# A change to a kernel

A Trainium2 kernel in raw Bass. Each change is traced through the code before it is run; then its result is given, and at the end why.

## The inputs

From the reference program:

~~~python
kernel_name = 'mk_decoder_preln_d4_seqx_r8_040d6f'
~~~

The reference program's inputs, by name, type and shape:

~~~text
x: float32 [8, 128, 128]
ctx_1024: float32 [8, 128, 128]
mask_BxS2_bf1: bool [8, 128]
L0_attn_ln_w: float32 [128]
L0_attn_ln_b: float32 [128]
L0_attn_W_in: float32 [128, 512]
L0_attn_conv_w: float32 [256, 1, 4]
L0_attn_conv_b: float32 [256]
L0_attn_W_xproj: float32 [256, 136]
L0_attn_W_dt: float32 [8, 256]
L0_attn_b_dt: float32 [256]
L0_attn_A_log: float32 [256, 64]
L0_attn_D: float32 [256]
L0_attn_W_out: float32 [256, 128]
L0_xattn_W_q: float32 [128, 128]
L0_xattn_W_kv: float32 [128, 256]
L0_xattn_W_c: float32 [128, 128]
L0_ffn_gate_weight: float32 [8, 128]
L0_ffn_w_gate: float32 [8, 64, 128]
L0_ffn_w_up: float32 [8, 64, 128]
L0_ffn_w_down: float32 [8, 128, 64]
L0_ffn_ws_gate: float32 [128, 128]
L0_ffn_ws_up: float32 [128, 128]
L0_ffn_ws_down: float32 [128, 128]
L1_attn_qkv_w: float32 [384, 128]
L1_attn_qkv_b: float32 [384]
L1_attn_proj_w: float32 [128, 128]
L1_attn_proj_b: float32 [128]
L1_attn_rel_pos_emb: float32 [255, 128]
L1_xattn_W: float32 [128, 256]
L1_xattn_b: float32 [128]
L1_ffn_Wg: float32 [128, 16]
L1_ffn_bg: float32 [16]
L1_ffn_bias: float32 [16]
L1_ffn_W1: float32 [16, 128, 256]
L1_ffn_b1: float32 [16, 256]
L1_ffn_W2: float32 [16, 256, 128]
L1_ffn_b2: float32 [16, 128]
L2_attn_wq: float32 [128, 128]
L2_attn_wk: float32 [128, 32]
L2_attn_wv: float32 [128, 32]
L2_attn_wo: float32 [128, 128]
L2_xattn_w_sim: float32 [384]
L2_xattn_b_sim: float32 [1]
L2_xattn_W_qv: float32 [512, 128]
L2_xattn_b_qv: float32 [128]
L2_ffn_ln1_w: float32 [128]
L2_ffn_ln1_b: float32 [128]
L2_ffn_ln2_w: float32 [128]
L2_ffn_ln2_b: float32 [128]
L2_ffn_Wqkv: float32 [128, 384]
L2_ffn_bqkv: float32 [384]
L2_ffn_Wo: float32 [128, 128]
L2_ffn_bo: float32 [128]
L2_ffn_gate_W: float32 [128, 8]
L2_ffn_fc1_w: float32 [8, 512, 128]
L2_ffn_fc1_b: float32 [8, 512]
L2_ffn_fc2_w: float32 [8, 128, 512]
L2_ffn_fc2_b: float32 [8, 128]
L3_attn_W_attn: float32 [128, 256]
L3_attn_b_attn: float32 [256]
L3_attn_W_k2: float32 [128, 128]
L3_attn_b_k2: float32 [128]
L3_attn_W_proj: float32 [128, 128]
L3_attn_b_proj: float32 [128]
L3_xattn_Wq: float32 [128, 128]
L3_xattn_bq: float32 [128]
L3_xattn_Wk: float32 [128, 128]
L3_xattn_bk: float32 [128]
L3_xattn_Wv: float32 [128, 128]
L3_xattn_bv: float32 [128]
L3_xattn_Wo: float32 [128, 128]
L3_xattn_bo: float32 [128]
L3_ffn_shared_up: float32 [512, 128]
L3_ffn_shared_gate: float32 [512, 128]
L3_ffn_shared_down: float32 [128, 512]
L3_ffn_routed_up: float32 [7, 512, 128]
L3_ffn_routed_gate: float32 [7, 512, 128]
L3_ffn_routed_down: float32 [7, 128, 512]
L3_ffn_router_w: float32 [7, 128]
~~~

## The kernel

This version passes the check below. Parts that the changes do not touch are left out, as marked.

~~~python
from contextlib import ExitStack
import numpy as np
import concourse.bass as bass
from concourse import mybir
F32 = mybir.dt.float32
BF16 = mybir.dt.bfloat16
U8 = mybir.dt.uint8
U32 = mybir.dt.uint32
I32 = mybir.dt.int32
ACT = mybir.ActivationFunctionType
ALU = mybir.AluOpType
AX = mybir.AxisListType
B, S, D = 8, 128, 128
# ... lines 14 to 29 left out
        self.sem, self.n, self.i, self.k = sem, 0, None, 0
# ... lines 31 to 47 left out
        self.sem, self.n, self.base = sem, 0, 0
# ... lines 49 to 51 left out
    def at(self, n):
        return self.base + n
class Ring:
    def __init__(self, sem, depth, spare=0):
        self.sem, self.depth, self.spare = sem, depth, spare
# ... lines 57 to 62 left out
    table, at = {}, 0
# ... lines 64 to 93 left out
class Model:
    def __init__(self, nc, ctx, dram):
# ... lines 96 to 132 left out
        self.normed, self.turned = sem("normed"), sem("turned")
# ... lines 134 to 151 left out
        self.sb, self.sem = sb, sem
# ... lines 153 to 167 left out
        at, n = ROWS_AT[name]
# ... lines 169 to 214 left out
class Norm:
# ... lines 216 to 224 left out
    def emit(self, block, complete=None):
# ... lines 226 to 228 left out
        def copy_turned(engine, half):
# ... lines 230 to 235 left out
            elif weight is None:
# ... lines 237 to 240 left out
        def _(dve):
# ... lines 242 to 258 left out
            dve.wait_ge(m.turned, 2 * n + 1)
# ... lines 260 to 267 left out
        def _(pe):
            pe.wait_ge(m.stats_ready, 2 * n + 1)
            keep_awake(nc, m, ps[:, HALF:], 8)
            for b in range(B):
                pe.wait_ge(m.normed, n * B + b + 1)
                t = nc.tensor.transpose(ps[:, b * S:(b + 1) * S], dst[:, b, :], m.w("ident"))
                if b % 4 == 3:
                    t.then_inc(m.turned, 1)
# ... lines 276 to 278 left out
        def _(act):
            act.wait_ge(m.turned, 2 * n + 2)
# ... lines 281 to 331 left out
        self.bank = {(0, 0): PT[0], (1, 0): PT[1], (0, 1): PO, (1, 1): back, (2, 0): scores[2], (2, 1): scores[3]}
# ... lines 333 to 339 left out
    def at(self, j, half):
        return self.order.index((j, half)) + 1
# ... lines 342 to 377 left out
        self.nc.scalar.activation(self.out(j, half), self.flat(self.bank[j, half]), ACT.Identity, bias=self.parts[j][3]
                                  ).then_inc(self.ready.sem, self.ready.by(1))
# ... lines 380 to 392 left out
        self.nc.vector.tensor_copy(m.V[:, :, :, 0:DH], m.XN[:].rearrange("p b (h d) -> p b h d", h=H)
                                   ).then_inc(self.values_ready.sem, self.values_ready.by(2))
    def set_spare(self):
        m = self.m
        for at, value in ((slice(DH, DH + 1), 1.0), (slice(DH + 1, None), 0.0)):
            self.nc.gpsimd.memset(m.V[:, :, :, at], value).then_inc(self.spare_set.sem, self.spare_set.by(1))
    def wait_ready(self, engine, j, half):
        if self.turn and (j, half) == (0, 0):
            engine.wait_ge(self.queries_added.sem, self.queries_added.at(1))
        else:
            engine.wait_ge(self.ready.sem, self.ready.at(self.ready_order.index((j, half)) + 1))
    def wait_values(self, pe, half):
        pe.wait_ge(self.values_ready.sem, self.values_ready.at(half + 1))
        if self.fresh and half == 0:
            pe.wait_ge(self.spare_set.sem, self.spare_set.at(2))
class Output:
    def __init__(self, nc, m, weight, bias_row=None, bias_times=1.0, target=None, norm=None):
        self.nc, self.m, self.weight, self.bias_row, self.bias_times = nc, m, weight, bias_row, bias_times
        self.Y = m.X if target is None else target
        self.norm = norm or (m.X, m.XN)
    def enter(self, call, ctx, sb, scores, PT):
        m = self.m
        self.OT = sb("OT", [D, T])
        self.turned_bank, self.sum_bank = scores[0:2], scores[2:4]
        self.turned, self.copied, self.projected = m.tally("o_turned"), m.tally("o_copied"), m.tally("o_projected")
        self.stage = Norm(self.nc, m, ctx, *self.norm, ps=PT[:].rearrange("p k j s -> p (k j s)"))
    def turn(self, b):
        t = self.nc.tensor.transpose(self.turned_bank[b // 4][:, b % 4, :], self.m.O[:, b, :], self.m.w("ident"))
        if b in (3, 6, 7):
            t.then_inc(self.turned.sem, self.turned.by(1))
    def copy(self, act, k):
        first, last = ((0, 4), (4, 7), (7, 8))[k]
        act.wait_ge(self.turned.sem, self.turned.at(k + 1))
        in_ = self.turned_bank[first // 4][:, first % 4:first % 4 + last - first, :]
        out = self.OT[:, first * S:last * S].rearrange("p (b s) -> p b s", s=S)
        self.nc.scalar.activation(out, in_, ACT.Copy).then_inc(self.copied.sem, self.copied.by(1))
    def project(self, b):
        t = self.nc.tensor.matmul(self.sum_bank[b // 4][:, b % 4, :], self.OT[:, b * S:(b + 1) * S], self.weight,
                                  start=True, stop=True)
        if b % 4 == 3:
            t.then_inc(self.projected.sem, self.projected.by(1))
    def wait_copied(self, pe, k):
        pe.wait_ge(self.copied.sem, self.copied.at(k + 1))
    def add_bias(self):
        self.m.dve_steps.inc(self.nc.vector.scalar_tensor_tensor(
            out=self.Y[:], in0=bcast_mid(self.bias_row, B), scalar=self.bias_times, in1=self.Y[:], op0=ALU.mult,
            op1=ALU.add))
    def add(self, dve, half):
        dve.wait_ge(self.projected.sem, self.projected.at(half + 1))
        if half == 0:
            dve.wait_ge(self.m.dve_steps.sem, self.m.dve_steps.n)
        bs = slice(4 * half, 4 * half + 4)
        return self.m.dve_steps.sem, self.m.dve_steps.inc(
            self.nc.vector.tensor_tensor(self.Y[:, bs, :], self.Y[:, bs, :], self.sum_bank[half], ALU.add))
def attend(nc, m, QT, KT, O, bias, beside=None, inputs=None, output=None, mixed=None):
    call = m.n_attn
    m.n_attn += 1
    U0, B0 = call * B * NG, call * B
    UNITS = B * NG
    with ExitStack() as ctx:
        sb = lambda name, shape, dt=F32: ctx.enter_context(nc.sbuf_tensor(f"{name}_a{call}", shape, dt))
        ps = lambda name, shape: ctx.enter_context(nc.psum_tensor(f"{name}{call}", shape, F32))
        KH = [sb(f"KH{i}", [D, HG, S]) for i in range(2)]
        shifted = [sb(f"shifted{i}", [S, HG, S]) for i in range(4)]
        PTs = [sb(f"PTs{i}", [S, HG, S]) for i in range(4)]
        POs = [sb(f"POs{i}", [128, NG, S]) for i in range(2)]
        nmax, rsum = sb("nmax", [S, 4, HG]), sb("rsum", [S, 2, H])
        score_banks = [ps(f"scores{i}_", [S, HG, S]) for i in range(4)]
        scores = [bank[:] for bank in score_banks]
        PTw = ps("PT", [S, 2, HG, S])
        PT = [PTw[:, i, :, :] for i in range(2)]
        PO_bank, back_bank = ps("PO", [128, NG, S]), ps("back", [S, NG, 128])
        PO, back = PO_bank[:], back_bank[:]
        if inputs is not None:
            inputs.enter(call, sb, scores, PT, PO, back)
        if output is not None:
            output.enter(call, ctx, sb, scores, PTw)
        block = ctx.enter_context(nc.Block())
        ident = m.w("ident")
        turned = inputs is not None and inputs.turn
# ... lines 473 to 480 stand in the diff
                    inputs.wait_ready(pool, 1, b // 4)
                nc.gpsimd.tensor_tensor(KH[b % 2][:], bcast_mid(KT[:, b * S:(b + 1) * S], HG),
                                        bcast_last(m.w("head_mask"), S), ALU.mult).then_inc(m.kh_ready, 1)
            if turned:
                inputs.add(pool, 1, 0)
            mask_keys(0)
            if inputs is not None and inputs.fresh:
                inputs.set_spare()
# ... lines 489 to 496 stand in the diff
            def add_bias(u):
                if u >= 4:
                    pe.wait_ge(m.exped, U0 + u - 3)
                elif u >= 2 and inputs is not None:
                    if inputs.v_source is not None:
                        pe.wait_ge(inputs.values_ready.sem, inputs.values_ready.at(u - 1))
                    else:
                        inputs.wait_ready(pe, 2, u - 2)
                for k, (w, x) in enumerate(bias(u % NG, u // NG)):
                    nc.tensor.matmul(scores[u % 4], w, x, start=(k == 0), stop=False)
            def score(u):
                g, b = u % NG, u // NG
                rows = slice(32 * g, 32 * g + 32)
                if g == 0:
                    pe.wait_ge(m.kh_ready, B0 + b + 1)
                    if inputs is not None and b % 4 == 0:
                        inputs.wait_ready(pe, 0, b // 4)
                nc.tensor.matmul(scores[u % 4], QT[rows, b * S:(b + 1) * S], KH[b % 2][rows, :, :], start=False,
                                 stop=True).then_inc(m.scored, 1)
            def turn(u):
                pe.wait_ge(m.exped, U0 + u + 1)
                if u >= 2:
                    pe.wait_ge(m.pt_copied, U0 + u - 1)
                elif turned:
                    pe.wait_ge(inputs.taken.sem, inputs.taken.at(inputs.at(0, 1)))
                for j in range(HG):
                    t = nc.tensor.transpose(PT[u % 2][:, j, :], shifted[u % 4][:, j, :], ident)
                t.then_inc(m.p_turned, 1)
            def weigh(u):
                g, b = u % NG, u // NG
                pe.wait_ge(m.pt_copied, U0 + u + 1)
                if g == 0 and b >= 1:
                    pe.wait_ge(m.po_copied, B0 + b)
                if g == 0 and inputs is not None:
                    if b == 0 and turned:
                        pe.wait_ge(inputs.taken.sem, inputs.taken.at(inputs.at(1, 1)))
                    elif b == 0:
                        inputs.wait_ready(pe, 0, 1)
                    if b % 4 == 0:
                        inputs.wait_values(pe, b // 4)
                for j in range(HG):
                    t = nc.tensor.matmul(PO[32 * j:32 * j + 32, g, :], m.V[:, b, g * HG + j, :], PTs[u % 4][:, j, :],
                                         start=True, stop=True)
                t.then_inc(m.weighed, 1)
            def turn_back(b):
                pe.wait_ge(m.po_copied, B0 + b + 1)
                if b >= 1:
                    pe.wait_ge(m.out_done, B0 + b)
                elif inputs is not None and not turned:
                    inputs.wait_ready(pe, 1, 1)
                for g in range(NG):
                    t = nc.tensor.transpose(back[:, g, :], POs[b % 2][:, g, :], ident)
                t.then_inc(m.turned_back, 1)
            if inputs is not None:
                for j, half in inputs.early:
                    inputs.product(pe, j, half)
                if inputs.v_source is not None:
                    for half in range(2):
                        inputs.values(half)
            for u in (0, 1):
                add_bias(u)
            if turned:
                inputs.product(pe, 0, 1)
            for u in (0, 1):
                score(u)
            for u in (2, 3):
                add_bias(u)
            for u in (2, 3):
                score(u)
            if inputs is not None and not turned:
                inputs.product(pe, 0, 1)
            for u in range(0, UNITS, 2):
                turn(u)
                turn(u + 1)
                if u + 4 < UNITS:
                    add_bias(u + 4)
                    add_bias(u + 5)
                if u == 0 and inputs is not None:
                    inputs.product(pe, 1, 1)
                if u % NG == 2 and u >= NG:
# ... lines 577 to 606 left out
        def _(dve):
# ... lines 608 to 631 left out
            if turned:
# ... lines 633 to 636 left out
            elif inputs is not None and inputs.v_bias is not None:
# ... lines 638 to 641 left out
            for u in range(0, UNITS, 2):
                copy(u)
                copy(u + 1)
                if u == 0 and turned:
# ... lines 646 to 655 left out
        def _(act):
# ... lines 657 to 670 left out
            if inputs is not None and not turned:
# ... lines 672 to 676 left out
            for u in range(0, UNITS, 2):
                exp(u)
                exp(u + 1)
                if u in (0, 2) and inputs is not None and not turned:
# ... lines 681 to 698 left out
        py = ctx.enter_context(nc.psum_tensor(f"tail_y{n}", [S, B, D], F32))
# ... lines 700 to 735 left out
        py = ctx.enter_context(nc.psum_tensor(f"sum_y{m.n_proj}", [S, B, D], F32))
# ... lines 737 to 958 left out
def scan_block(nc, m, u, gate, delta, du, A_pairs, D_order, B2, C2, Cz, du_stored, spread):
# ... lines 960 to 962 left out
    with ExitStack() as ctx:
# ... lines 964 to 971 left out
        py = decay[2][:].rearrange("p s i t -> p (s i) t")
# ... lines 973 to 984 left out
        table_summed, table_turned, table_copied, table_stored = (
            m.sem(f"table_{n}") for n in ("summed", "turned", "copied", "stored"))
        gated, widened, loaded_first = m.sem("mamba_gated"), m.sem("mask_widened"), m.sem("loaded_first")
# ... lines 988 to 1029 left out
        def _(pe):
# ... lines 1031 to 1088 left out
            for p in range(TILES // 2 + 5):
# ... lines 1090 to 1098 left out
                if p == TILES // 2 + 3:
                    pe.wait_ge(gated, 2)
# ... lines 1101 to 1103 left out
                if p == TILES // 2 + 4:
                    pe.wait_ge(gated, 4)
# ... lines 1106 to 1118 left out
            pe.wait_ge(gated, 5)
# ... lines 1120 to 1163 left out
        def gate_at(dve, c, first, end):
            at = slice(first * S, end * S)
            dve.wait_ge(y_copied, IC * (end - 1) + c + 1)
            nc.vector.tensor_tensor(du[:, c, at], du[:, c, at], gate[:, c, at], ALU.mult).then_inc(gated, 1)
# ... lines 1168 to 1199 left out
class Route:
# ... lines 1201 to 1211 left out
    def emit(self, block):
# ... lines 1213 to 1217 left out
        def _(dve):
# ... lines 1219 to 1224 left out
            elif kind == "softmax_all":
# ... lines 1226 to 1282 left out
        def _(act):
# ... lines 1284 to 1286 left out
            elif kind == "softmax_all":
# ... lines 1288 to 1293 left out
def sparse_stage(nc, m, layer, routed, FC, kind, func, weights, source, rows=(), b2=None, gated=False, last=False,
# ... lines 1295 to 1300 left out
    F = FC * 128
    down = 2 * F if gated else F
    WIDTH = down + F + (0 if gated else FC)
    UPS, HIDS, LAG = (2, 3, 1) if gated else (3, 4, 2)
    TURNS = 2 if gated else 1
    XTS = 3
    BESIDE = 2 * FC if gated else 0
# ... lines 1308 to 1310 left out
    with ExitStack() as ctx:
        sb = lambda name, shape, dt=F32: ctx.enter_context(nc.sbuf_tensor(f"{name}_s{call}", shape, dt))
        bank = lambda name: ctx.enter_context(nc.psum_tensor(f"{name}_s{call}", [128, HALF], F32))
        sem = lambda name: m.tally(name)
# ... lines 1315 to 1323 left out
        hid = [sb(f"hid{i}", [128, FC, 128]) for i in range(HIDS)]
# ... lines 1325 to 1327 left out
        G = [bank(f"G{i}") for i in range(UPS)]
        turned_ps = [bank(f"turned{i}") for i in range(TURNS)]
        Y = [bank(f"Y{i}") for i in range(2)]
        if gated:
# ... lines 1332 to 1334 left out
            shared_hid = [m.pos_bias[:].rearrange("p (c x) s -> p c (x s)", c=FC), sb("shared_hid", [128, FC, HALF])[:]]
            shared_loaded, shared_down = sem("shared_loaded"), sem("shared_down")
# ... lines 1337 to 1340 left out
        begun = sem("begun")
# ... lines 1342 to 1345 left out
        scattered, last_scattered = sem("scattered"), sem("last_scattered")
# ... lines 1347 to 1349 left out
        turned, turned_copied, up_done, acted, hid_ready = (
            sem(n) for n in ("turned", "turned_copied", "up_done", "acted", "hid_ready"))
# ... lines 1352 to 1354 left out
        hidden = hid_ready if gated else acted
# ... lines 1356 to 1362 left out
            residual_added = sem("residual_added")
            @block.gpsimd
            def _(pool):
                nc.gpsimd.tensor_tensor(m.X[:], m.X[:], residual[:], ALU.add).then_inc(residual_added.sem, residual_added.by(1))
        route.emit(block)
        @block.sync
        def _(sp):
            def fetch(j):
                e = sp.value_load(expert_i[0:1, j:j + 1], min_val=0, max_val=E - 1)
                if j >= DEEP:
                    sp.wait_ge(downed.sem, downed.at(j - DEEP + 1))
                sp.dma_start(W[j % DEEP], weights[bass.ds(e, 1)].squeeze(0)).then_inc(w_loaded[j % DEEP].sem, w_loaded[j % DEEP].by(16))
            if gated:
                sp.dma_start(shared[:], weights[E]).then_inc(shared_loaded.sem, shared_loaded.by(16))
            sp.wait_ge(listed.sem, listed.at(1))
            for j in range(min(DEEP, NB)):
                fetch(j)
            sp.wait_ge(scattered.sem, scattered.at(16 * 12))
            sp.wait_ge(last_scattered.sem, last_scattered.at(16 * 4))
            for q, js in enumerate(GROUPS):
                rows = slots[js[0] * 128:(js[-1] + 1) * 128, :].rearrange("(j p) d -> p j d", p=128)
                sp.dma_start(xs[:, js[0]:js[-1] + 1, :], rows).then_inc(slots_loaded[q].sem, slots_loaded[q].by(16))
            for j in range(DEEP, NB):
                fetch(j)
            sp.wait_ge(returned.sem, returned.at(16 * NB))
            for half in range(2):
                for k in range(2):
                    rows = m.dram["results"][k * T + half * HALF:k * T + (half + 1) * HALF, :]
                    sp.dma_start(back[:, k, halves[half], :], rows.rearrange("(b t) d -> t b d", t=S)
                                 ).then_inc(brought[half].sem, brought[half].by(16))
            if last:
                for half in range(2):
                    sp.wait_ge(combined.sem, combined.at(half + 1))
                    sp.dma_start(m.dram["out"][:, halves[half], :], m.X[:, halves[half], :]).then_inc(m.stored, 16)
        @block.gpsimd
        def _(pool):
            nc.gpsimd.tensor_copy(rows_out[:, :, :, D].bitcast(I32), m.w("numbers").rearrange("p (k b) -> p k b", k=2)
                                  ).then_inc(numbered.sem, numbered.by(1))
            pool.wait_ge(m.slots_set, 48)
            pool.wait_ge(numbered.sem, numbered.at(1))
            pool.wait_ge(copied_out.sem, copied_out.at(2))
            pool.wait_ge(weight_set.sem, weight_set.at(1))
            pool.wait_ge(placed.sem, placed.at(1))
            for b in range(B):
                for k in range(2):
                    g = k * B + b
                    done = scattered if b < 6 else last_scattered
                    nc.gpsimd.indirect_dma_start(slots, bass.IndirectOffsetOnAxis(ap=slot_i[:, g:g + 1], axis=0),
                                                 rows_out[:, k, b, :], None).then_inc(done.sem, done.by(16))
            for j in range(NB):
                pool.wait_ge(y_weighed.sem, y_weighed.at(j + 1))
                number = xs[:, j, D:D + 1].bitcast(I32)
                nc.gpsimd.indirect_dma_start(results, bass.IndirectOffsetOnAxis(ap=number, axis=0), xs[:, j, 0:D], None
                                             ).then_inc(returned.sem, returned.by(16))
        @block.tensor
        def _(pe):
            def turn(q):
                pe.wait_ge(slots_loaded[q].sem, slots_loaded[q].at(16))
                if q >= TURNS:
                    pe.wait_ge(turned_copied.sem, turned_copied.at(q - TURNS + 1))
                for j in GROUPS[q]:
                    t = nc.tensor.transpose(turned_ps[q % TURNS][:, j % 4 * 128:(j % 4 + 1) * 128], xs[:, j, 0:D],
                                            m.w("ident"))
                t.then_inc(turned.sem, turned.by(1))
            def up(j):
                u = BESIDE + j
                pe.wait_ge(w_loaded[j % DEEP].sem, w_loaded[j % DEEP].at(16 * (j // DEEP + 1)))
                pe.wait_ge(turned_copied.sem, turned_copied.at(j // 4 + 1))
                if u >= UPS:
                    pe.wait_ge(hidden.sem, hidden.at(u - UPS + 1))
                x = XT[j // 4 % XTS][:, j % 4 * 128:(j % 4 + 1) * 128]
                for fc in range(FC):
                    at = slice(fc * 128, (fc + 1) * 128)
                    t = nc.tensor.matmul(G[u % UPS][:, at], W[j % DEEP][:, at], x, start=True, stop=True)
                for fc in range(FC if gated else 0):
                    at = slice(fc * 128, (fc + 1) * 128)
                    t = nc.tensor.matmul(U[u % UPS][:, at], W[j % DEEP][:, F + fc * 128:F + (fc + 1) * 128], x,
                                         start=True, stop=True)
                t.then_inc(up_done.sem, up_done.by(1))
            def to_down(j):
# ... lines 1443 to 1448 stand in the diff
                                         start=(fc == 0), stop=(fc == FC - 1))
                t.then_inc(downed.sem, downed.by(1))
            def shared_up(u):
                half, fc = u // FC, u % FC
                if u >= UPS:
                    pe.wait_ge(hid_ready.sem, hid_ready.at(u - UPS + 1))
                for ps, at in ((G, fc * 128), (U, F + fc * 128)):
                    t = nc.tensor.matmul(ps[u % UPS][:], shared[:, at:at + 128], m.XNT[:, cols(half)], start=True,
                                         stop=True)
                t.then_inc(up_done.sem, up_done.by(1))
            def shared_to_down(half):
                pe.wait_ge(hid_ready.sem, hid_ready.at(FC * (half + 1)))
                for b in range(B // 2):
                    for fc in range(FC):
                        t = nc.tensor.matmul(four(Y[half])[:, b, :], shared_hid[half][:, fc, b * S:(b + 1) * S],
                                             shared[:, down + fc * 128:down + (fc + 1) * 128],
                                             start=(fc == 0), stop=(fc == FC - 1))
                t.then_inc(shared_down.sem, shared_down.by(1))
            if gated:
                pe.wait_ge(shared_loaded.sem, shared_loaded.at(16))
                for u in range(UPS):
                    shared_up(u)
            pe.wait_ge(steps.sem, route.onehot_value)
            chosen = onehot[:].rearrange("p e g -> p (e g)")
# ... lines 1473 to 1485 stand in the diff
                    t = nc.tensor.transpose(norm.ps[0:EP, b * S:(b + 1) * S], comb[:, b, :], m.w("ident"))
                    if b % 4 == 3:
                        t.then_inc(comb_turned.sem, comb_turned.by(1))
                for b in range(B):
                    if b % 4 == 0:
                        pe.wait_ge(comb_copied.sem, comb_copied.at(b // 4 + 1))
                    t = nc.tensor.matmul(four(G[b // 4])[:, b % 4, :], combT[:, b * S:(b + 1) * S], b2, start=True,
                                         stop=True)
# ... lines 1494 to 1501 stand in the diff
                up(j)
                if j % 4 == 1 and j // 4 + 1 < len(GROUPS):
                    turn(j // 4 + 1)
                if j >= LAG:
                    to_down(j - LAG)
            for j in range(NB - LAG, NB):
                to_down(j)
        @block.scalar
        def _(act):
            for k in range(2):
                nc.scalar.activation(rows_out[:, k, :, 0:D], source[:], ACT.Copy).then_inc(copied_out.sem, copied_out.by(1))
            m.load_table(act, func)
            if gated:
                for u in range(BESIDE + NB):
                    act.wait_ge(up_done.sem, up_done.at(u + 1))
                    if u >= 2:
                        act.wait_ge(hid_ready.sem, hid_ready.at(u - 1))
                    nc.scalar.activation(silu[u % 2][:], G[u % UPS][:], func).then_inc(acted.sem, acted.by(1))
            else:
                for half in range(2):
                    act.wait_ge(comb_turned.sem, comb_turned.at(half + 1))
                    nc.scalar.activation(combT[:, cols(half)], norm.ps[0:EP, cols(half)], ACT.Copy
                                         ).then_inc(comb_copied.sem, comb_copied.by(1))
                for j in range(NB):
                    act.wait_ge(up_done.sem, up_done.at(j + 1))
                    if j >= HIDS:
                        act.wait_ge(downed.sem, downed.at(j - HIDS + 1))
                    for fc in range(FC):
                        t = nc.scalar.activation(hid[j % HIDS][:, fc, :], G[j % UPS][:, fc * 128:(fc + 1) * 128], func,
                                                 bias=W[j % DEEP][:, down + F + fc:down + F + fc + 1])
                    t.then_inc(acted.sem, acted.by(1))
        @block.vector
        def _(dve):
            iota = m.w("iota16")
            nc.vector.tensor_copy(rows_out[:, :, :, D + 1], route.wt[:].rearrange("p b k -> p k b")
                                  ).then_inc(weight_set.sem, weight_set.by(1))
            seen3 = seen[:].rearrange("p (e g) -> p e g", g=16)
            dve.wait_ge(ranked.sem, ranked.at(1))
            steps.done(dve, nc.vector.tensor_tensor_scan(seen[:], m.run_on[:, 0:N], rank[:, 0:N], 0.0, ALU.mult, ALU.add))
            steps.done(dve, nc.vector.scalar_tensor_tensor(
                out=count[:], in0=bcast_mid(iota, EP), scalar=128.0, in1=bcast_last(seen3[:, :, 15], 16), op0=ALU.mult,
                op1=ALU.is_lt))
            steps.done(dve, nc.vector.tensor_reduce(blocks[:], count[:], AX.X, ALU.add))
            steps.done(dve, nc.vector.tensor_tensor_scan(ends[:], m.run_on[:, 256:256 + EP], blocks[:], 0.0, ALU.mult,
                                                         ALU.add))
            steps.done(dve, nc.vector.tensor_tensor(first[:], ends[:], blocks[:], ALU.subtract))
            steps.done(dve, nc.vector.scalar_tensor_tensor(
                out=place[:], in0=bcast_last(first[:], 16), scalar=128.0, in1=seen3, op0=ALU.mult, op1=ALU.add))
            steps.done(dve, nc.vector.tensor_tensor(
                place[:], place[:], rank[:, N:2 * N].rearrange("p (e g) -> p e g", g=16), ALU.add))
            steps.done(dve, nc.vector.tensor_tensor(place[:], place[:], onehot[:], ALU.mult))
            steps.done(dve, nc.vector.tensor_reduce(slot[:], place[:].rearrange("p e g -> p g e"), AX.X, ALU.add))
            nc.vector.tensor_copy(slot_i[:], slot[:]).then_inc(placed.sem, placed.by(1))
            steps.done(dve, nc.vector.tensor_tensor(past[:], bcast_last(m.w("iota128")[0:1, 0:NB], EP),
                                                    bcast_mid(ends[0:1, :], NB), ALU.is_ge))
            steps.done(dve, nc.vector.tensor_reduce(expert[:], past[:], AX.X, ALU.add))
            nc.vector.tensor_scalar(expert_i[:], expert[:], float(E - 1), None, ALU.min).then_inc(listed.sem, listed.by(1))
            def gate(u, out):
                dve.wait_ge(acted.sem, acted.at(u + 1))
                nc.vector.tensor_tensor(out, silu[u % 2][:], U[u % UPS][:], ALU.mult).then_inc(hid_ready.sem, hid_ready.by(1))
            def copy_turned(q):
                n = len(GROUPS[q]) * 128
                dve.wait_ge(turned.sem, turned.at(q + 1))
                if q >= XTS:
                    dve.wait_ge(up_done.sem, up_done.at(BESIDE + 4 * (q - XTS + 1)))
                out, in_ = XT[q % XTS][:, 0:n], turned_ps[q % TURNS][:, 0:n]
                if affine is None:
                    t = nc.vector.tensor_scalar(out, in_, m.run_on[:, 1:2], None, ALU.mult)
                else:
                    t = nc.vector.tensor_scalar(out, in_, affine[0], affine[1], ALU.mult, ALU.add)
                t.then_inc(turned_copied.sem, turned_copied.by(1))
            def weigh(j):
                dve.wait_ge(downed.sem, downed.at(j + 1))
                nc.vector.tensor_scalar(xs[:, j, 0:D], Y[j % 2][:, 0:D], xs[:, j, D + 1:D + 2], None,
                                        ALU.mult).then_inc(y_weighed.sem, y_weighed.by(1))
            def begin(half, done):
                dve.wait_ge(done.sem, done.at(half + 1))
                x = m.X[:, halves[half], :]
                source = Y if gated else G
                nc.vector.tensor_tensor(x, x, four(source[half]), ALU.add).then_inc(begun.sem, begun.by(1))
# ... lines 1582 to 1590 stand in the diff
                v = steps.inc(nc.vector.tensor_tensor(part[:], oh[:, 1], bcast_last(route.wt[:, :, 1], EP), ALU.mult))
                dve.wait_ge(steps.sem, v)
                nc.vector.tensor_tensor(comb[:], comb[:], part[:], ALU.add).then_inc(comb_ready.sem, comb_ready.by(1))
                if residual is not None:
                    dve.wait_ge(residual_added.sem, residual_added.at(1))
                begin(0, b2_done)
                begin(1, b2_done)
            copy_turned(0)
            for j in range(NB):
                if gated:
                    if j >= HIDS:
                        dve.wait_ge(downed.sem, downed.at(j - HIDS + 1))
                    gate(BESIDE + j, hid[j % HIDS][:].rearrange("p c s -> p (c s)"))
                if j >= LAG + 1:
                    weigh(j - LAG - 1)
                if j % 4 == 1 and j // 4 + 1 < len(GROUPS):
                    copy_turned(j // 4 + 1)
            for j in range(NB - LAG - 1, NB):
                weigh(j)
        def combine(dve, half):
            dve.wait_ge(brought[half].sem, brought[half].at(32))
            x = m.X[:, halves[half], :]
            steps.done(dve, nc.vector.tensor_tensor(x, x, back[:, 0, halves[half], :], ALU.add))
            nc.vector.tensor_tensor(x, x, back[:, 1, halves[half], :], ALU.add).then_inc(combined.sem, combined.by(1))
            return combined.sem, combined.at(half + 1)
        if last:
            @block.vector
            def _(dve):
                for half in range(2):
                    combine(dve, half)
        else:
            norm.emit(block, combine)
def ffn0_stage(nc, m):
    C, EC = 5, 4
    units = [(c, half) for c in range(C) for half in range(2)]
    spreads = [(c, half) for c in range(EC) for half in range(2)]
    cols = lambda half: slice(half * HALF, (half + 1) * HALF)
    with ExitStack() as ctx:
        sb = lambda name, shape, dt=F32: ctx.enter_context(nc.sbuf_tensor(f"{name}_f0", shape, dt))
        comb, combT = sb("comb", [S, B, 8]), sb("combT", [128, T])
        hid, up = sb("hid", [128, C, T]), sb("up", [128, C, T])
        wg, wu, wd = (m.w(f"L0f_{k}") for k in "gud")
        at = lambda c: slice(c * 128, (c + 1) * 128)
        hid_ready, spread_done, spread_used = (m.sem(n) for n in ("f0_hidden", "f0_spread", "f0_spread_used"))
        with ExitStack() as inner:
            psum = lambda name: [inner.enter_context(nc.psum_tensor(f"{name}_f0_{i}", [128, HALF], F32))
                                 for i in range(2)]
            G, U, P = psum("G"), psum("U"), psum("P")
            route = Route(nc, m, inner, 8, m.w("L0f_router"), "sigmoid", comb[:])
            block = inner.enter_context(nc.Block())
            base_p, base_e = m.n_proj, m.n_evac
            m.n_proj += len(units)
            m.n_evac += len(units)
            k = m.n_turn
            m.n_turn += 2
            route.emit(block)
            @block.tensor
            def _(pe):
                for u, (c, half) in enumerate(units):
                    if u >= 2:
                        pe.wait_ge(m.evac, base_e + u - 1)
                    for ps, w in ((G, wg), (U, wu)):
                        t = nc.tensor.matmul(ps[u % 2][:], w[:, at(c)], m.XNT[:, cols(half)], start=True, stop=True)
                    t.then_inc(m.proj, 1)
                    if u == 5:
                        pe.wait_ge(m.dve_steps.sem, route.comb_value)
                        for b in range(B):
                            t = nc.tensor.transpose(P[b // 4][0:8, b % 4 * S:(b % 4 + 1) * S], comb[:, b, :],
                                                    m.w("ident"))
                            if b % 4 == 3:
                                t.then_inc(m.comb_turned, 1)
                pe.wait_ge(m.comb_copied, k + 2)
                for u, (c, half) in enumerate(spreads):
                    if u >= 2:
                        pe.wait_ge(spread_used, u - 1)
                    nc.tensor.matmul(P[u % 2][:], m.w("L0f_sel")[:, at(c)], combT[:, cols(half)], start=True,
                                     stop=True).then_inc(spread_done, 1)
            @block.scalar
            def _(act):
                for u, (c, half) in enumerate(units):
# ... lines 1671 to 1694 left out
def cross_attention0(nc, m):
    m.V = m.sb("V", [S, B, H, 32])
    m.pos_parts = [m.sb(f"pos_part{k}", [S, H, S], BF16) for k in range(3)]
    with ExitStack() as ctx:
# ... lines 1699 to 1706 left out
        def split_bias(pool, k):
# ... lines 1708 to 1711 left out
            elif k < 4:
# ... lines 1713 to 1717 left out
        attend(nc, m, QT, KT, m.O, bias=hidden, beside=split_bias, inputs=inputs, output=Output(nc, m, m.w("L0x_o")))
# ... lines 1719 to 2005 left out
def ffn3_stage(nc, m):
    sparse_stage(nc, m, "L3f", 7, 4, "softmax_all", ACT.Silu, m.dram["L3f_w"], m.XN, gated=True, last=True)
# ... lines 2008 to 2029 left out
    for name, (at, n) in table.items():
# ... lines 2031 to 2040 left out
    row, at = 32 * g + 8 * q + 4 * j + r, 64 * j + 32 * (g // 2) + 8 * q + 4 * (g % 2) + r
# ... lines 2042 to 2084 left out
    both = np.where((f == 0) | (f == S // 2), 1.0, 2.0)[:, None] / S
# ... lines 2086 to 2175 left out
~~~

## The check

Each version is built for the chip and then run in the instruction-level simulator with its race detector on. The run must end, and the outputs must be finite and agree with the reference within bounds. A version can fail by a data race, a semaphore race, a deadlock, NaN or inf, wrong values, a read of memory that it has not written, or a refusal by the build. The simulator fills memory that was never written with NaN and refuses most reads of bytes that still belong to an earlier tile.

## Change 1, to the kernel above

~~~diff
--- before.py
+++ after.py
@@ -473,8 +473,6 @@
         @block.gpsimd
         def _(pool):
             def mask_keys(b):
-                if beside is not None and b >= 2:
-                    beside(pool, b - 2)
                 if b >= 2:
                     pool.wait_ge(m.scored, U0 + (b - 1) * NG)
                 if inputs is not None and b % 4 == 0:
@@ -489,8 +487,12 @@
             mask_keys(1)
             if turned:
                 inputs.add(pool, 0, 1)
+            mask_keys(2)
+            if turned:
                 inputs.add(pool, 1, 1)
-            for b in range(2, B):
+            for b in range(3, B):
+                if beside is not None:
+                    beside(pool, b - 3)
                 mask_keys(b)
         @block.tensor
         def _(pe):
@@ -1443,6 +1445,8 @@
                 pe.wait_ge(hidden.sem, hidden.at(BESIDE + j + 1))
                 if j >= 2:
                     pe.wait_ge(y_weighed.sem, y_weighed.at(j - 1))
+                elif gated:
+                    pe.wait_ge(begun.sem, begun.at(j + 1))
                 for fc in range(FC):
                     t = nc.tensor.matmul(Y[j % 2][:, 0:D], hid[j % HIDS][:, fc, :],
                                          W[j % DEEP][:, down + fc * 128:down + (fc + 1) * 128],
@@ -1473,13 +1477,10 @@
             nc.tensor.matmul(rank[:, 0:N], m.onesb[:], chosen, start=True, stop=True)
             nc.tensor.matmul(rank[:, N:2 * N], m.not_earlierb[:], chosen, start=True, stop=True).then_inc(ranked.sem, ranked.by(1))
             if gated:
-                for u in range(UPS, 6):
+                for u in range(UPS, 2 * FC):
                     shared_up(u)
-                shared_to_down(0)
-                for u in range(6, 2 * FC):
-                    shared_up(u)
-                shared_to_down(1)
-                pe.wait_ge(begun.sem, begun.at(2))
+                for half in range(2):
+                    shared_to_down(half)
             else:
                 pe.wait_ge(comb_ready.sem, comb_ready.at(1))
                 for b in range(B):
@@ -1494,8 +1495,8 @@
                     if b % 4 == 3:
                         t.then_inc(b2_done.sem, b2_done.by(1))
                 pe.wait_ge(begun.sem, begun.at(2))
-            pe.wait_ge(scattered.sem, scattered.at(16 * 12))
-            for i in range(4 if gated else 14):
+                pe.wait_ge(scattered.sem, scattered.at(16 * 12))
+            for i in range(0 if gated else 14):
                 nc.tensor.matmul(Y[1][:], m.identb[:], m.q_mask[:, 0:4 * S], start=True, stop=True)
             turn(0)
             for j in range(NB):
@@ -1582,9 +1583,8 @@
             if gated:
                 for u in range(2 * FC):
                     gate(u, shared_hid[u // FC][:, u % FC, :])
-                    if u == 5:
-                        begin(0, shared_down)
-                begin(1, shared_down)
+                for half in range(2):
+                    begin(half, shared_down)
             else:
                 oh = onehot[:].rearrange("p e (k b) -> p k b e", k=2)
                 v = steps.inc(nc.vector.tensor_tensor(comb[:], oh[:, 0], bcast_last(route.wt[:, :, 0], EP), ALU.mult))
~~~

### Trace

1. Hunks in order.
 - `mask_keys` loses its `beside(pool, b - 2)` call.
 - The Pool queue of `attend` gets `mask_keys(2)` between `inputs.add(pool, 0, 1)` and `inputs.add(pool, 1, 1)`. The loop runs over `range(3, B)` and calls `beside(pool, b - 3)`. Touched: `KH[0]`, `m.kh_ready`, `m.scored`, and the adds' semaphores.
 - `to_down(j)`: for gated and j < 2, a new wait `begun.at(j + 1)` guards `Y[0]` and `Y[1]`.
 - The PE's gated branch issues all `shared_up`, then both `shared_to_down`, and loses its wait on `begun.at(2)`.
 - The `scattered` wait moves under the non-gated branch, and the warm matmuls into `Y[1]` drop to 0 when gated.
 - On DVE, `begin(0, shared_down)` moves from after gate 5 to after gate 7.

2. Trip counts of `beside`. Before: b = 2..7 gave k = 0..5. After: b = 3..7 gives k = 0..4. So k = 5 is never called. Does k = 5 carry work? In `cross_attention0`, `split_bias(pool, k)` has a first branch that is left out and then `elif k < 4:`. Three bf16 parts `pos_parts` are written. Splitting a value into three parts takes three roundings and two subtractions, five steps, which k = 0..4 can hold, and an `elif k < 4` after a test for the rounding steps would leave 5 empty. The deciding lines 1708 to 1717 are left out, so this stays a residual risk. The printed lines show no work at k = 5.

3. Do the later `beside` calls arrive too late? Each k from 0 to 4 now runs one b later, the last at b = 7, still inside the block of this `attend`. No printed wait inside `attend` names a `beside` result.

4. `mask_keys(2)` moved earlier. It waits `m.scored >= U0 + (2-1)*NG` = U0+4, with NG = 4 from `rows = slice(32 * g, ...)`. Units 0..3 are b = 0 and are the readers of `KH[0]`, so overwriting it is ordered. It reads `KT[:, 2S:3S]`, which is in half 0, covered by the `wait_ready(pool, 1, 0)` made for b = 0. The `b % 4 == 0` wait does not apply at b = 2.

5. Can this block the Pool queue for ever? Pool now needs scored = U0+4 before `add(pool, 1, 1)`. On PE, `score(3)` precedes the `for u` loop, and `inputs.product(pe, 1, 1)` stands inside that loop at u == 0. The half (1, 1) result cannot exist before that product, so nothing up to `score(3)` can depend on `add(1, 1)`; otherwise the earlier version would itself have a cycle through the PE queue. `score(0..3)` needs `kh_ready` B0+1, given by `mask_keys(0)`, earlier on Pool. `product(pe, 0, 1)` comes before the scores, and `add(0, 1)` is still ahead of `mask_keys(2)`. No cycle.

6. Counts there. `add(1, 0)`, `add(0, 1)`, `add(1, 1)` keep their mutual order, so the tally order holds. `kh_ready` is incremented only by the `mask_keys` calls, still 0, 1, 2, 3...7. `mask_keys(4)` with `wait_ready(pool, 1, 1)` comes after `add(1, 1)` on the queue. `add(1, 1)` might share a scratch with KH? `inputs.enter(call, sb, scores, PT, PO, back)` is not given KH, so it does not.

7. Gated stage, numbers: FC = 4, UPS = 2, HIDS = 3, LAG = 1, TURNS = 1, BESIDE = 8. PE: `shared_up` 0, 1, the rank matmuls, `shared_up` 2..7, `shared_to_down` 0, 1. `shared_up(7)` waits `hid_ready.at(6)`, the gate of u = 5, which frees `G[1]`/`U[1]`. DVE runs gates 0..7 without waiting on PE's down work. ACT at u waits `up_done.at(u+1)` and `hid_ready.at(u-1)`. The pipeline advances. `shared_to_down(0)` waits hid_ready 4 and half 1 waits 8; both are reached.

8. `begin(0)` waits shared_down 1 and reads `Y[0]` while PE may write `Y[1]` in `shared_to_down(1)`. Each is one `[128, HALF]` fp32 bank, so they differ. The Trainium skill's PSUM page makes the bank × quadrant the unit of collision, so this is clean. `begin(1)` waits shared_down 2.

9. The removed `begun.at(2)` on PE protected Y against routed work. First trips: `to_down(0)` is issued at j = 1 and writes `Y[0]` with `start=True`. It now waits `begun.at(1)`, which increments when `begin(0)` completes. `to_down(1)` writes `Y[1]` and waits `begun.at(2)`. `to_down(2)` waits `y_weighed.at(1)`, the reader of `Y[0]`. The last trips use y_weighed likewise. Both begun increments come from DVE in order. Closed for Y.

10. Did that wait also guard other banks? `up(0)` is u = 8 and waits `hid_ready.at(7)`: gate 6 was the reader of `U[0]`, and it had waited for ACT's read of `G[0]`. `up(1)` waits 8. `turn(0)` writes `turned_ps[0]`, after `slots_loaded[0]`. If rank or router logits share that bank (lines left out), the slots load follows `scattered` and `last_scattered`, which follow `placed`, which follows every DVE read of rank. The chain holds either way. If rank shared a Y bank, `shared_to_down` waits hid_ready 4, and the DVE gates follow the rank reads, each passed through `steps.done`.

11. The removed `scattered.at(16 * 12)` on PE. Does `turn(0)` need it? SP waits scattered 16*12 and last_scattered 16*4 before issuing the slots DMA, and PE waits `slots_loaded[q].at(16)`, the full count. The data is ordered without the PE wait. `for i in range(0 ...)` emits nothing, so no write to `Y[1]` races with `begin(1)`.

12. SBUF side. `hid[0..2]` and XT are written by DVE after `begin(1)`, which waits for shared_down 2, so PE's reads of `shared_hid` and `m.XNT` are finished before those writes, as they were before. `silu[u % 2]` is guarded by `hid_ready.at(u - 1)`.

13. X written by `begin`, read later by `combine` on DVE. The same-engine read needs an ordering: begun 2 reaches PE at `to_down(1)`, then downed 2, `weigh(1)`, y_weighed, the results DMA `returned` at 16*NB, then `brought`, which `combine` waits on. `begin(0)` is covered through begun 2 and begun 1 likewise.

14. Deadlock in the routed loop. j = 0: `up(0)` needs `turned_copied` 1, given by DVE `copy_turned(0)` after `begin(1)`, which needs shared_down 2, already issued ahead on PE. j = 1: `up(1)`, `turn(1)` waiting for copy 1, then `to_down(0)` waiting hid_ready 9, given by gate(8). DVE at j = 0 performs gate(8) with acted 9. Nothing there waits on a later PE item. The non-gated branch keeps begun 2, scattered and 14 warm matmuls in order.

15. Weighing. The riskiest new access is `to_down(0)`/`to_down(1)` overwriting Y after the blanket wait is gone; `pe.wait_ge(begun.sem, begun.at(j + 1))` closes it. What remains is the dropped k = 5 of `beside`, whose body is unseen but whose visible `elif k < 4` suggests nothing is lost. The forecast is a pass.

Verdict before the run: it passes the check (chance of passing: 88 in 100).

### Result

The version passed the check. It also gave the right result on a Trainium2 chip.

## Why change 1 passed

A near version failed with a data race:

~~~text
PsumBankConflict: PSUM bank conflict (core 0): PE WRITE(Y1_s2) and the earlier DVE READ(Y1_s2) both use PSUM bank 5, partitions 0-31, and nothing orders them: the earlier instruction is DVE instruction #1415 and engine PE is only synchronized with DVE instructions through #1413.
Prior Instruction I-17317 : DVE TensorTensor wait:S[moe_shared_down]>=2 out=[dt.float32@X_set+512:[[1024, 128], [1, 512]]] in=[dt.float32@X_set+512:[[1024, 128], [1, 512]], dt.float32@Y1_s2_set:[[512, 128], [1, 512]]] op=AluOpType.add  update:S[moe_begun]++1
[cut]
~~~

From that version to this one:

~~~diff
--- before.py
+++ after.py
@@ -1446,4 +1446,6 @@
                 if j >= 2:
                     pe.wait_ge(y_weighed.sem, y_weighed.at(j - 1))
+                elif gated:
+                    pe.wait_ge(begun.sem, begun.at(j + 1))
                 for fc in range(FC):
                     t = nc.tensor.matmul(Y[j % 2][:, 0:D], hid[j % HIDS][:, fc, :],
@@ -1494,6 +1496,6 @@
                         t.then_inc(b2_done.sem, b2_done.by(1))
                 pe.wait_ge(begun.sem, begun.at(2))
-            pe.wait_ge(scattered.sem, scattered.at(16 * 12))
-            for i in range(4 if gated else 14):
+                pe.wait_ge(scattered.sem, scattered.at(16 * 12))
+            for i in range(0 if gated else 14):
                 nc.tensor.matmul(Y[1][:], m.identb[:], m.q_mask[:, 0:4 * S], start=True, stop=True)
             turn(0)
~~~

The change drops the tensor queue's `pe.wait_ge(begun.sem, begun.at(2))` in the gated branch, which had kept every later PE write to `Y` behind both `begin` reads. The easiest place to break is the next PE write to a `Y` bank. `begin(1, shared_down)` reads `Y[1]` on DVE. In this version the next writers are `to_down(0)` on `Y[0]` and `to_down(1)` on `Y[1]`, and `elif gated: pe.wait_ge(begun.sem, begun.at(j + 1))` holds each behind its reader. From j = 2 on, `y_weighed.at(j - 1)` does so.

The near version lacked that `elif` and still issued four matmuls into `Y[1]` ahead of `turn(0)`. Its message pairs a PE write of `Y1_s2` with DVE `I-17317`, the add that waits `moe_shared_down>=2` and increments `moe_begun`: that is `begin(1)`. PE was synchronized only through DVE #1413, while the read is #1415. The PE instruction is not named, but it can only be a warm matmul: `to_down(1)` comes after `up(0)`, whose `turned_copied.at(1)` is given by `copy_turned(0)`, later than `begin(1)` on DVE. For the same reason the `elif` wait repeats an order that PE already has, and what removes the reported fault is that the warm matmuls are gone. This version emits none of those matmuls when gated.

The rule comes from the message and the PSUM page: two engines on one bank and quadrant need an order. `scattered` gave none: it is incremented by Pool's scatter DMAs, which Pool issues after waiting for `placed`, incremented on DVE before `begin`, and without waiting for anything that follows `begin`.

The trace in hindsight. The forecast was right. Step 11 decided it, by noting that no warm matmul is left to write `Y[1]`; step 9 covers the writes that remain. Step 13 holds: `begun` is incremented by DVE at each `begin` and both waits, `begun.at(1)` and `begun.at(2)`, are met before `to_down(1)`, so the chain does cover both adds. Step 7 is false in "TURNS = 1": the code has `TURNS = 2 if gated else 1`, so it is 2 here. Step 14 is false for the same reason in "`turn(1)` waiting for copy 1": `if q >= TURNS` gives `turn(1)` no `turned_copied` wait in the gated stage. Neither slip changes the forecast. Steps 2, 3, 6 and 10 rested on left-out lines or a guess: the body of `split_bias`, the adds' scratch, and the banks of the rank and router tensors. The pass settles in the simulator that dropping `beside` with k = 5 and the reordered Pool queue do no harm.

To carry over. When a blanket wait before a group of PSUM writes is removed, find for each bank the next write on that queue, filler matmuls included, and check that it is ordered behind that bank's last reader, by its own wait or by an order that the queue already has.
